# Cross-attention: the high/low split of the exponentials trails the exponential by one step, with the step schedule reordered

A Trainium2 kernel in raw Bass, reviewed for correctness before it was run.

## The reference

~~~python
import numpy as np
import jax
import jax.numpy as jnp
def _softmax(x, axis=-1):
    return jax.nn.softmax(x, axis=axis)
def _gelu(x):
    return jax.nn.gelu(x, approximate=True)
def _silu(x):
    return jax.nn.silu(x)
def _sigmoid(x):
    return jax.nn.sigmoid(x)
def _layernorm(x, axis=-1, eps=1e-05):
    m = jnp.mean(x, axis=axis, keepdims=True)
    v = jnp.var(x, axis=axis, keepdims=True)
    return (x - m) / jnp.sqrt(v + eps)
def _scatter_add(tgt, idx, src, axis=0):
    return tgt.at[idx].add(src)
def _segment_sum(src, seg, n):
    return jax.ops.segment_sum(src, seg, n)
kernel_name = 'mk_decoder_postln_d1_seqx_r8_80e7e4'
def setup_inputs(seed: int=0):
    np.random.seed(seed)
    _w = jnp.asarray
    def _rec_inputs():
        import jax
        import jax.numpy as jnp
        _rk = jax.random.key(seed)
        x = -0.0005207 + 1.001 * jax.random.normal(jax.random.fold_in(_rk, 1), (4, 256, 512), jnp.float32)
        _lenS = 256 - jax.random.randint(jax.random.fold_in(_rk, 7), (4,), 0, max(1, 256 // 4) + 1, jnp.int32)
        _lenS2 = 1601 - jax.random.randint(jax.random.fold_in(_rk, 8), (4,), 0, max(1, 1601 // 4) + 1, jnp.int32)
        _ctx_4096P = jax.random.normal(jax.random.fold_in(_rk, 11), (4, 16, 512), jnp.float32)
        _ctx_4096c = jax.random.dirichlet(jax.random.fold_in(_rk, 511), 0.3 * jnp.ones((16,), jnp.float32), (4, 1601))
        _ctx_4096t = jnp.einsum('bsk,bkd->bsd', _ctx_4096c, _ctx_4096P)
        _ctx_4096t = _ctx_4096t * jax.lax.rsqrt(jnp.mean(jnp.square(_ctx_4096t)) + 1e-12) * 0.953939
        ctx_4096 = -0.00010331 + 0.999899 * (_ctx_4096t + 0.3 * jax.random.normal(jax.random.fold_in(_rk, 611), (4, 1601, 512), jnp.float32))
        return (x, ctx_4096)
    x, ctx_4096 = _rec_inputs()
    def _L0_attn_setup():
        import jax, jax.numpy as jnp
        import numpy as np
        HIDDEN = 512
        N_HEADS = 32
        N_KV_HEADS = 8
        HEAD_DIM = 128
        ROPE_THETA = 10000.0
        Q_SIZE = N_HEADS * HEAD_DIM
        KV_SIZE = N_KV_HEADS * HEAD_DIM
        N_KV_GROUPS = N_HEADS // N_KV_HEADS
        SCALING = HEAD_DIM ** (-0.5)
        def _rope_cos_sin(T, dtype):
            inv_freq = 1.0 / ROPE_THETA ** (jnp.arange(0, HEAD_DIM, 2, dtype=jnp.float32) / HEAD_DIM)
            pos = jnp.arange(T, dtype=jnp.float32)
            freqs = jnp.einsum('t,f->tf', pos, inv_freq)
            emb = jnp.concatenate([freqs, freqs], axis=-1)
            return (jnp.cos(emb).astype(dtype), jnp.sin(emb).astype(dtype))
        def _rotate_half(x):
            x1, x2 = jnp.split(x, 2, axis=-1)
            return jnp.concatenate([-x2, x1], axis=-1)
        def _apply_rope(q, k, cos, sin):
            cos = cos[None, None]
            sin = sin[None, None]
            q = q * cos + _rotate_half(q) * sin
            k = k * cos + _rotate_half(k) * sin
            return (q, k)
        key = jax.random.key(seed)
        k1, k2, k3 = jax.random.split(key, 3)
        B, T = (2, 256)
        hidden_states = jax.random.normal(k1, (B, T, HIDDEN), dtype=jnp.float32)
        w_qkv = jax.random.normal(k2, (HIDDEN, Q_SIZE + 2 * KV_SIZE), dtype=jnp.float32) * HIDDEN ** (-0.5)
        w_o = jax.random.normal(k3, (Q_SIZE, HIDDEN), dtype=jnp.float32) * Q_SIZE ** (-0.5)
        return {'hidden_states': hidden_states, 'w_qkv': w_qkv, 'w_o': w_o}
    _L0_attn_all = _L0_attn_setup()
    _L0_attn_in = {k: v for k, v in _L0_attn_all.items() if k in ('w_qkv', 'w_o')}
    del _L0_attn_all
    def _L0_xattn_setup():
        import jax, jax.numpy as jnp
        import numpy as np
        B, Q, D = (8, 64, 512)
        CTX = 512
        H, KV, HD = (16, 4, 96)
        G = H // KV
        key = jax.random.key(seed)
        ks = jax.random.split(key, 6)
        s = 0.02
        return {'latents': jax.random.normal(ks[0], (B, Q, D), jnp.float32), 'context': jax.random.normal(ks[1], (B, CTX, D), jnp.float32), 'Wq': jax.random.normal(ks[2], (H * HD, D), jnp.float32) * s, 'Wk': jax.random.normal(ks[3], (KV * HD, D), jnp.float32) * s, 'Wv': jax.random.normal(ks[4], (KV * HD, D), jnp.float32) * s, 'Wo': jax.random.normal(ks[5], (D, H * HD), jnp.float32) * s}
    _L0_xattn_all = _L0_xattn_setup()
    _L0_xattn_in = {k: v for k, v in _L0_xattn_all.items() if k in ('Wq', 'Wk', 'Wv', 'Wo')}
    del _L0_xattn_all
    def _L0_ffn_setup():
        import jax, jax.numpy as jnp
        import numpy as np
        B_, S, D_IN, D_OUT = (4, 256, 512, 512)
        N, RANK, ALPHA = (8, 16, 32)
        SCALE = ALPHA / RANK
        key = jax.random.key(seed)
        kx, ka, kb, kw, kbias = jax.random.split(key, 5)
        x = jax.random.normal(kx, (B_, S, D_IN), dtype=jnp.float32)
        lora_A = jax.random.normal(ka, (N, RANK, D_IN), dtype=jnp.float32) * (1.0 / np.sqrt(D_IN))
        lora_B = jax.random.normal(kb, (N, D_OUT, RANK), dtype=jnp.float32) * (1.0 / np.sqrt(RANK))
        W = jax.random.normal(kw, (D_OUT, D_IN), dtype=jnp.float32) * (1.0 / np.sqrt(D_IN))
        bias = jax.random.normal(kbias, (D_OUT,), dtype=jnp.float32) * 0.01
        lora_weights = jnp.full((N,), 1.0 / N, dtype=jnp.float32)
        return {'x': x, 'lora_A': lora_A, 'lora_B': lora_B, 'W': W, 'bias': bias, 'lora_weights': lora_weights}
    _L0_ffn_all = _L0_ffn_setup()
    _L0_ffn_in = {k: v for k, v in _L0_ffn_all.items() if k in ('lora_A', 'lora_B', 'W', 'bias', 'lora_weights')}
    del _L0_ffn_all
    return {'x': x, 'ctx_4096': ctx_4096, 'L0_attn_w_qkv': _L0_attn_in['w_qkv'], 'L0_attn_w_o': _L0_attn_in['w_o'], 'L0_xattn_Wq': _L0_xattn_in['Wq'], 'L0_xattn_Wk': _L0_xattn_in['Wk'], 'L0_xattn_Wv': _L0_xattn_in['Wv'], 'L0_xattn_Wo': _L0_xattn_in['Wo'], 'L0_ffn_lora_A': _L0_ffn_in['lora_A'], 'L0_ffn_lora_B': _L0_ffn_in['lora_B'], 'L0_ffn_W': _L0_ffn_in['W'], 'L0_ffn_bias': _L0_ffn_in['bias'], 'L0_ffn_lora_weights': _L0_ffn_in['lora_weights']}
def reference(x, ctx_4096, L0_attn_w_qkv, L0_attn_w_o, L0_xattn_Wq, L0_xattn_Wk, L0_xattn_Wv, L0_xattn_Wo, L0_ffn_lora_A, L0_ffn_lora_B, L0_ffn_W, L0_ffn_bias, L0_ffn_lora_weights):
    import jax
    import jax.numpy as jnp
    def _L0_attn_ref(hidden_states, w_qkv, w_o):
        import jax, jax.numpy as jnp
        import numpy as np
        HIDDEN = 512
        N_HEADS = 32
        N_KV_HEADS = 8
        HEAD_DIM = 128
        ROPE_THETA = 10000.0
        Q_SIZE = N_HEADS * HEAD_DIM
        KV_SIZE = N_KV_HEADS * HEAD_DIM
        N_KV_GROUPS = N_HEADS // N_KV_HEADS
        SCALING = HEAD_DIM ** (-0.5)
        def _rope_cos_sin(T, dtype):
            inv_freq = 1.0 / ROPE_THETA ** (jnp.arange(0, HEAD_DIM, 2, dtype=jnp.float32) / HEAD_DIM)
            pos = jnp.arange(T, dtype=jnp.float32)
            freqs = jnp.einsum('t,f->tf', pos, inv_freq)
            emb = jnp.concatenate([freqs, freqs], axis=-1)
            return (jnp.cos(emb).astype(dtype), jnp.sin(emb).astype(dtype))
        def _rotate_half(x):
            x1, x2 = jnp.split(x, 2, axis=-1)
            return jnp.concatenate([-x2, x1], axis=-1)
        def _apply_rope(q, k, cos, sin):
            cos = cos[None, None]
            sin = sin[None, None]
            q = q * cos + _rotate_half(q) * sin
            k = k * cos + _rotate_half(k) * sin
            return (q, k)
        B, T, _ = hidden_states.shape
        qkv = hidden_states @ w_qkv
        q, k, v = jnp.split(qkv, [Q_SIZE, Q_SIZE + KV_SIZE], axis=-1)
        q = q.reshape(B, T, N_HEADS, HEAD_DIM).transpose(0, 2, 1, 3)
        k = k.reshape(B, T, N_KV_HEADS, HEAD_DIM).transpose(0, 2, 1, 3)
        v = v.reshape(B, T, N_KV_HEADS, HEAD_DIM).transpose(0, 2, 1, 3)
        cos, sin = _rope_cos_sin(T, q.dtype)
        q, k = _apply_rope(q, k, cos, sin)
        qg = q.reshape(B, N_KV_HEADS, N_KV_GROUPS, T, HEAD_DIM)
        att = jnp.einsum('bkgtd,bksd->bkgts', qg, k) * SCALING
        causal = jnp.tril(jnp.ones((T, T), dtype=bool))
        att = jnp.where(causal, att, -jnp.inf)
        att = jax.nn.softmax(att, axis=-1)
        y = jnp.einsum('bkgts,bksd->bkgtd', att, v)
        y = y.reshape(B, N_HEADS, T, HEAD_DIM).transpose(0, 2, 1, 3).reshape(B, T, Q_SIZE)
        return y @ w_o
    def _L0_xattn_ref(latents, context, Wq, Wk, Wv, Wo):
        import jax, jax.numpy as jnp
        import numpy as np
        B, Q, D = (8, 64, 512)
        CTX = 512
        H, KV, HD = (16, 4, 96)
        G = H // KV
        b, q_len, _ = latents.shape
        hidden = jnp.concatenate([context, latents], axis=1)
        s_len = hidden.shape[1]
        q = (latents @ Wq.T).reshape(b, q_len, H, HD)
        k = (hidden @ Wk.T).reshape(b, s_len, KV, HD)
        v = (hidden @ Wv.T).reshape(b, s_len, KV, HD)
        q = q.transpose(0, 2, 1, 3).reshape(b, KV, G, q_len, HD)
        k = k.transpose(0, 2, 1, 3)
        v = v.transpose(0, 2, 1, 3)
        scale = 1.0 / jnp.sqrt(jnp.asarray(HD, q.dtype))
        scores = jnp.einsum('bkgqd,bksd->bkgqs', q, k) * scale
        attn = jax.nn.softmax(scores.astype(jnp.float32), axis=-1).astype(q.dtype)
        out = jnp.einsum('bkgqs,bksd->bkgqd', attn, v)
        out = out.reshape(b, H, q_len, HD).transpose(0, 2, 1, 3).reshape(b, q_len, H * HD)
        return out @ Wo.T
    def _L0_ffn_ref(x, lora_A, lora_B, W, bias, lora_weights):
        import jax, jax.numpy as jnp
        import numpy as np
        B_, S, D_IN, D_OUT = (4, 256, 512, 512)
        N, RANK, ALPHA = (8, 16, 32)
        SCALE = ALPHA / RANK
        h = jnp.einsum('bsd,nrd->nbsr', x, lora_A)
        coef = (SCALE * lora_weights)[:, None, None]
        lora_out = jnp.einsum('nbsr,nor->bso', h, lora_B * coef)
        base = jnp.einsum('bsd,od->bso', x, W) + bias
        return base + lora_out
    x = _layernorm(x + _L0_attn_ref(x, L0_attn_w_qkv, L0_attn_w_o), axis=-1)
    x = _layernorm(x + _L0_xattn_ref(x, ctx_4096, L0_xattn_Wq, L0_xattn_Wk, L0_xattn_Wv, L0_xattn_Wo), axis=-1)
    x = _layernorm(x + _L0_ffn_ref(x, L0_ffn_lora_A, L0_ffn_lora_B, L0_ffn_W, L0_ffn_bias, L0_ffn_lora_weights), axis=-1)
    return x
_drawn_inputs = setup_inputs
def setup_inputs(seed=0):
    import zlib
    import numpy as np
    out = dict(_drawn_inputs(seed))
    spreads = {'L0_ffn_lora_weights': (0.125, 0.2)}
    factors = {'L0_xattn_Wq': 5.222, 'L0_xattn_Wk': 5.206, 'L0_ffn_bias': 8.0}
    for name, (base, spread) in spreads.items():
        noise = np.random.default_rng([zlib.crc32(name.encode()), seed]).standard_normal(out[name].shape)
        drawn = base * np.exp(spread * noise) if base else spread * noise
        out[name] = jnp.asarray(drawn.astype(out[name].dtype))
    for name, factor in factors.items():
        out[name] = (out[name] * factor).astype(out[name].dtype)
    return out
~~~

## The kernel before

This version passed the check below.

Parts that the change does not touch are left out, as marked.

~~~python
from contextlib import ExitStack
import concourse.bass as bass
import numpy as np
from concourse import mybir
F32 = mybir.dt.float32
F32R = mybir.dt.float32r
ALU = mybir.AluOpType
ACT = mybir.ActivationFunctionType
X = mybir.AxisListType.X
P = 128
BANK = 512
HI, LO = 0, 1
PARTS = ((HI, HI), (HI, LO), (LO, HI))
NEG = -1e30
B, T, D = 4, 256, 512
TOK = B * T
C = D // P
TILES = TOK // P
EPS = 1e-5
KVH, GRP, HD = 8, 4, 128
NHALF, HALF = 2, 512
SCALE_A = HD ** -0.5
FEAT_A = (GRP + 2) * HD
CTX, KV2, G2, HD2 = 1601, 4, 4, 96
H2 = KV2 * G2
CTXP = CTX + 1
S2 = CTXP + T
SCALE_B = HD2 ** -0.5
# ... lines 29 to 31 left out
ROWB = HD2
def f(ap):
    return ap.bitcast(F32)
class Sem:
    def __init__(self, nc, stack, name, per=0, start=0):
        self.sem, self.per, self.start = stack.enter_context(nc.semaphore(name)), per, start
    def at(self, g, k):
        return g * self.per + (k + self.start)
TILE_V, TILE_K = GRP + 1, GRP
ROPED = (TILE_K, *range(GRP))
UNITS = 2 * B
# ... lines 43 to 63 left out
RINGED = ("proj", "vtr", "max", "row", "wo")
def self_attention(nc, x_t, x_rows, w_qkv, w_o, cos_t, sin_t, mask, eye, acc):
# ... lines 66 to 70 left out
    NR = len(ROPED)
    with ExitStack() as st:
        def sb(name, shape, dt=F32):
            return st.enter_context(nc.sbuf_tensor(name, shape, dt))
# ... lines 75 to 98 left out
        ring = [st.enter_context(nc.psum_tensor(f"a_ring{i}", [P, BANK], F32)) for i in range(2)]
        ps_s = [st.enter_context(nc.psum_tensor(f"a_s{i}", [P, 2 * BANK], F32)) for i in range(2)]
        ps_o = st.enter_context(nc.psum_tensor("a_o", [P, BANK], F32))
        ps_l = st.enter_context(nc.psum_tensor("a_l", [P, BANK], F32))
# ... lines 103 to 162 left out
        def _(pe):
# ... lines 164 to 204 left out
            def shift_row(step, g):
# ... lines 206 to 211 left out
                mm.then_inc(full.sem, 1)
            def scores(u, g):
                b, hp = u // 2, u % 2
                q0, heads = (b % 2) * T, slice(1 + 2 * hp, 3 + 2 * hp)
                pe.wait_ge(row_made.sem, row_made.at(g, u + 1))
                pe.wait_ge(exp_done.sem, exp_done.at(g, u - 1))
                s = ps_s[u % 2]
                for kt in range(2):
# ... lines 220 to 227 left out
            def values(u, g):
                b = u // 2
                pe.wait_ge(v_lo.sem, v_lo.at(g, b // 2 + 1))
                pe.wait_ge(p_hi.sem, p_hi.at(g, u + 1))
                pe.wait_ge(p_lo.sem, p_lo.at(g, u + 1))
                pe.wait_ge(y_made.sem, y_made.at(g, u))
                late = [x[:].rearrange("p (h q) -> p h q", h=2)[:, :, P:T] for x in (ps_o, ps_l)]
# ... lines 235 to 239 left out
                for kt in range(2):
                    for m in (HI, LO):
                        mm = pe.matmul(late[1] if kt else ps_l[:], ones[:], pr[:, u % 2, m, 2 * T * kt:2 * T + T * kt],
                                       start=kt == 0 and m == HI, stop=kt == 1 and m == LO, skip_group_check=True)
                mm.then_inc(pv_done.sem, 1)
            def output(step, g):
                _, b, tt = step
# ... lines 247 to 268 left out
        def _(act):
            act.sem_inc(exp_done.sem, 2)
            for c in range(C):
                act.wait_ge(x_in.sem, 16 * C)
                act.activation(xt[:, HI, c, :], x_stage(c), ACT.Copy).then_inc(x_hi.sem, 1)
            def split_w(g):
                act.wait_ge(w_in.sem, w_in.at(g, 16))
                for c in range(C):
                    act.activation(w[:, HI, c, :], raw[:, c, :], ACT.Copy).then_inc(w_hi.sem, 1)
            split_w(0)
            def body(g, last):
                for step in sched:
# ... lines 281 to 284 left out
                    if kind == "proj" and arg[1] == TILE_V:
                        act.wait_ge(full.sem, full.at(g, k + 1))
                        act.activation(vt[:], bank[:], ACT.Copy).then_inc(vt_made.sem, 1)
                        if arg[0] == 0:
                            act.wait_ge(wo_in.sem, wo_in.at(g, 16))
                            for h in range(GRP):
                                act.activation(wo[:, HI, h, :], raw[:, h, 0:D], ACT.Copy).then_inc(wo_hi.sem, 1)
                    elif kind == "proj":
                        r = arg[0] * NR + ROPED.index(arg[1])
# ... lines 294 to 298 left out
                    elif kind == "vtr":
                        act.wait_ge(full.sem, full.at(g, k + 1))
                        act.activation(v[:, HI].rearrange("p t d -> p (t d)"), bank[:], ACT.Copy).then_inc(v_hi.sem, 1)
                    elif kind == "row":
                        act.wait_ge(full.sem, full.at(g, k + 1))
                        act.activation(row[:, arg[0] % 2, arg[1], :], bank[0:1, :], ACT.Copy).then_inc(row_made.sem, 1)
                    elif kind == "scores":
                        u = arg[0]
                        act.wait_ge(s_made.sem, s_made.at(g, u + 1))
                        act.wait_ge(p_lo.sem, p_lo.at(g, u - 1))
                        act.activation(pf[:, u % 2, :], ps_s[u % 2][:, 0:3 * T], ACT.Exp, scale=SCALE_A)\
                           .then_inc(exp_done.sem, 1)
                        act.wait_ge(masked.sem, masked.at(g, 2 * u + 2))
                        if u >= 2:
                            act.wait_ge(pv_done.sem, pv_done.at(g, u - 1))
                        act.activation(pr[:, u % 2, HI, :], pf[:, u % 2, :], ACT.Copy).then_inc(p_hi.sem, 1)
                        if u >= 4 and not last:
                            c = u - 4
                            act.wait_ge(full.sem, full.at(g, place[("proj", 1, ROPED[-1])] + 1))
                            act.wait_ge(w_in.sem, w_in.at(g + 1, 16))
                            act.activation(w[:, HI, c, :], raw[:, c, :], ACT.Copy).then_inc(w_hi.sem, 1)
            loop(act, body)
        @blk.vector
        def _(dve):
# ... lines 323 to 337 left out
            def body(g, last):
                for step in sched:
# ... lines 340 to 369 left out
                    elif kind == "scores":
                        u = arg[0]
                        dve.wait_ge(p_hi.sem, p_hi.at(g, u + 1))
                        dve.tensor_tensor(pr[:, u % 2, LO, :], pf[:, u % 2, :], f(pr[:, u % 2, HI, :]), ALU.subtract)\
                           .then_inc(p_lo.sem, 1)
                    elif kind == "pv":
                        u = arg[0]
                        b, hp = u // 2, u % 2
                        dve.wait_ge(pv_done.sem, pv_done.at(g, u + 1))
                        dve.reciprocal(rsum[:], ps_l[:]).then_inc(r_made.sem, 1)
                        dve.wait_ge(r_made.sem, r_made.at(g, u + 1))
# ... lines 381 to 393 left out
        def _(pool):
            pool.sem_inc(rope_lo.sem, 2)
            pool.sem_inc(y_lo.sem, 2)
            for c in range(C):
                pool.wait_ge(x_hi.sem, c + 1)
                pool.tensor_tensor(xt[:, LO, c, :], x_stage(c), f(xt[:, HI, c, :]), ALU.subtract).then_inc(x_lo.sem, 1)
            def split_w(g, c):
                pool.wait_ge(w_hi.sem, w_hi.at(g, c + 1))
                pool.tensor_tensor(w[:, LO, c, :], raw[:, c, :], f(w[:, HI, c, :]), ALU.subtract).then_inc(w_lo.sem, 1)
            for c in range(C):
                split_w(0, c)
# ... lines 405 to 408 left out
            def body(g, last):
                for step in sched:
# ... lines 411 to 425 left out
                    elif kind == "scores":
                        u = arg[0]
                        pool.wait_ge(exp_done.sem, exp_done.at(g, u + 1))
                        pool.sem_inc(held.sem, 1)
                        for i, blocks in enumerate((pf[:, u % 2, 0:2 * T].rearrange("p (h q) -> p h q", h=2)[:, :, 0:P],
# ... lines 431 to 433 left out
                        if u >= 4 and not last:
                            split_w(g + 1, u - 4)
                    elif kind == "pv":
                        u = arg[0]
                        b, hp = u // 2, u % 2
                        pool.wait_ge(y_hi.sem, y_hi.at(g, u + 1))
                        pool.tensor_tensor(y[:, b % 2, LO, 2 * hp:2 * hp + 2, :].rearrange("p h q -> p (h q)"),
                                           yf[:, u % 2, :],
                                           f(y[:, b % 2, HI, 2 * hp:2 * hp + 2, :].rearrange("p h q -> p (h q)")),
                                           ALU.subtract).then_inc(y_lo.sem, 1)
            loop(pool, body)
def between(nc, eye, wq, acc, x1_dram, x1t_dram, q_dram):
    with ExitStack() as st:
        def sb(name, shape, dt=F32):
            return st.enter_context(nc.sbuf_tensor(name, shape, dt))
        def sem(name, start=0):
            return Sem(nc, st, name, 0, start).sem
        idf = sb("m_idf", [P, P])
        stats, mv = sb("m_stats", [P, TILES, 6]), sb("m_mv", [P, TILES, 2])
# ... lines 453 to 458 left out
        ps_t = [st.enter_context(nc.psum_tensor(f"m_t{i}", [P, BANK], F32)) for i in range(2)]
        ps_q = [st.enter_context(nc.psum_tensor(f"m_q{i}", [P, BANK], F32)) for i in range(4)]
# ... lines 461 to 513 left out
        def _(act):
            act.wait_ge(eps_done, 1)
            act.activation(std[:], mv[:, :, 1], ACT.Sqrt).then_inc(std_done, 1)
            for c in range(C):
                act.wait_ge(w_in, 16 * C)
                act.activation(w[:, HI, c, :], wraw[:, c, :], ACT.Copy).then_inc(w_hi, 1)
            for t in range(TILES):
                act.wait_ge(turned, t + 1)
                act.activation(x1t[:, :, t * P:(t + 1) * P], ps_t[t % 2][:].rearrange("p (c t) -> p c t", c=C), ACT.Copy)\
                   .then_inc(xt_f, 1)
            for k, (h, n) in enumerate(steps):
                act.wait_ge(q_full, k + 1)
                if k >= 4:
                    act.wait_ge(q_out[k % 4], 32 * (k // 4))
                act.activation(q[:, k % 4, HI, :], ps_q[k % 4][0:HD2, :], ACT.Copy).then_inc(q_hi, 1)
        @blk.vector
        def _(dve):
# ... lines 531 to 540 left out
            for t in range(TILES):
                dve.tensor_scalar(acc[:, t, :], acc[:, t, :], mv[:, t, 0:1], rstd[:, t:t + 1], ALU.subtract, ALU.mult)\
                   .then_inc(x1_done, 1)
            for t in range(TILES):
# ... lines 545 to 547 left out
                dve.wait_ge(xt_hi, t + 1)
                dve.tensor_tensor(xt[:, LO, :, at], x1t[:, :, at], f(xt[:, HI, :, at]), ALU.subtract).then_inc(xt_lo, 1)
            for k, (h, n) in enumerate(steps):
                dve.wait_ge(q_hi, k + 1)
                dve.tensor_tensor(q[:, k % 4, LO, :], ps_q[k % 4][0:HD2, :], f(q[:, k % 4, HI, :]), ALU.subtract)\
                   .then_inc(q_lo, 1)
        @blk.gpsimd
        def _(pool):
            for c in range(C):
                pool.wait_ge(w_hi, c + 1)
                pool.tensor_tensor(w[:, LO, c, :], wraw[:, c, :], f(w[:, HI, c, :]), ALU.subtract).then_inc(w_lo, 1)
CH = 256
CHUNKS = [(i * CH, CH) for i in range(6)] + [(6 * CH, S2 - 6 * CH)]
CHMAX = CHUNKS[-1][1]
TILES_OF_CHUNK = [[2 * i, 2 * i + 1] for i in range(6)] + [[14, 12, 13]]
GROUPS = 2 * KV2
PAIRS = (NT2 + 1) // 2
STEPS = GROUPS * PAIRS
MAXW = ((0, 2 * BANK), (2 * BANK, S2 - 2 * BANK))
def projections():
    s = []
    for j in range(len(CHUNKS)):
        s += [("k", j, kv) for kv in range(KV2)] + [("v", j, t) for t in TILES_OF_CHUNK[j]]
    return s
def schedule_b():
    s = []
    proj = projections()
    last_v = [p for p in proj if p[0] == "v" and p[1] == len(CHUNKS) - 1]
    s += [("proj", k) for k, p in enumerate(proj) if p not in last_v]
    maxes = [("max", 0, i) for i in range(8)]
    for p in last_v:
        s += maxes[:2] + [("proj", proj.index(p))]
        maxes = maxes[2:]
    s += maxes + [("row", 0)]
    for k in range(STEPS):
        g, j = divmod(k, PAIRS)
        more = g + 1 < GROUPS
        if more and j == 0:
            s += [("max", g + 1, 0)]
        if more and j == PAIRS - 1:
            s += [("row", g + 1)]
        s += [("scores", k)]
        if more and j < PAIRS - 1:
            s += [("max", g + 1, j + 1)]
        if k >= 2:
            s += [("pv", k - 2)]
        if g and j == 3:
            s += [("sums", g - 1)]
        if g and j == 4:
            s += [("spread", g - 1)]
    return s + [("pv", STEPS - 2), ("pv", STEPS - 1), ("sums", GROUPS - 1), ("spread", GROUPS - 1)]
def cross_attention(nc, ctx_t, wk, wv, eye, x1t_dram, q_dram, y_dram):
    sched = schedule_b()
    proj = projections()
    NP = len(proj)
    NCH = len(CHUNKS)
    with ExitStack() as st:
        def sb(name, shape, dt=F32):
            return st.enter_context(nc.sbuf_tensor(name, shape, dt))
        def sem(name, per=0, start=0):
            return Sem(nc, st, name, per, start)
        kt = sb("b_kt", [ROWB + 1, 2, KV2, S2], F32R)
        v = sb("b_v", [P, 2, NT2, KV2, HD2 + 1], F32R)
        w_k, w_v = sb("b_wk", [P, 2, C, KV2 * HD2], F32R), sb("b_wv", [P, 2, C, KV2 * HD2], F32R)
        q = sb("b_q", [ROWB + 1, 2, 2, G2 * T], F32R)
        hraw = sb("b_hraw", [P, C, CHMAX])
        hid = sb("b_hid", [P, 2, 2, C, CHMAX], F32R)
        pf = sb("b_pf", [P, 2, 2 * BANK])
        pr = sb("b_pr", [P, 2, 2, 2 * BANK], F32R)
        o = sb("b_o", [HD2 + 1, BANK])
        yf = sb("b_yf", [HD2, BANK])
        y = sb("b_y", [HD2, 2, BANK], F32R)
# ... lines 620 to 623 left out
        ps_s = [st.enter_context(nc.psum_tensor(f"b_s{i}", [P, 2 * BANK], F32)) for i in range(2)]
        ps_m = st.enter_context(nc.psum_tensor("b_m", [P, 2 * BANK], F32))
        ps_o = st.enter_context(nc.psum_tensor("b_o_ps", [P, BANK], F32))
        ps_x = st.enter_context(nc.psum_tensor("b_x", [P, BANK], F32))
# ... lines 628 to 632 left out
        full, kv_hi, kv_lo = sem("b_full", NP), sem("b_kv_hi", NP), sem("b_kv_lo", NP)
        m_full, mx_made = sem("b_m_full", 8 * GROUPS), sem("b_mx_made", 8 * GROUPS, 1)
        neg_made, row_full, row_made = sem("b_neg_made", GROUPS), sem("b_row_full", GROUPS), sem("b_row_made", GROUPS)
        s_made, exp_done = sem("b_s_made", STEPS, 40), sem("b_exp_done", STEPS, 2)
        p_hi, p_lo, pv_done = sem("b_p_hi", STEPS), sem("b_p_lo", STEPS, 2), sem("b_pv_done", STEPS)
        o_out, sums, recips, spread = sem("b_o_out", GROUPS, 1), sem("b_sums", GROUPS), sem("b_recips", GROUPS), sem("b_spread", GROUPS)
        y_made, y_hi, y_lo = sem("b_y_made", GROUPS, 1), sem("b_y_hi", GROUPS), sem("b_y_lo", GROUPS, 1)
        y_out = sem("b_y_out", 16 * GROUPS, 16)
        held = sem("b_held")
        blk = st.enter_context(nc.Block())
        def bank_of(k):
            s = ps_s[(k % 4) // 2]
            return s[:, (k % 2) * BANK:(k % 2 + 1) * BANK]
        def keys_of(k):
            j = k % PAIRS
            return [(i, 2 * j + i) for i in range(2) if 2 * j + i < NT2]
        def shape_of(k):
            tiles = keys_of(k)
            return KT2[tiles[-1][1]][1], BANK * len(tiles)
        def w_stage(c):
            n = KV2 * HD2
            return pf[:].rearrange("p a b -> p (a b)")[:, c * n:(c + 1) * n]
        def split_hidden(act, b, j):
            n = CHUNKS[j][1]
            act.wait_ge(h_in.sem, h_in.at(b, 16 * (j + 1) + (16 if j == NCH - 1 else 0)))
            if j >= 2:
                act.wait_ge(full.sem, full.at(b, max(k for k, p in enumerate(proj) if p[1] == j - 2) + 1))
            act.activation(hid[:, j % 2, HI, :, 0:n], hraw[:, :, 0:n], ACT.Copy).then_inc(h_hi.sem, 1)
        @blk.sync
        def _(sp):
            sp.dma_start(idf[:], eye).then_inc(eye_in.sem, 16)
            for i, src in enumerate((wk, wv)):
                if i:
                    sp.wait_ge(w_lo.sem, C)
                sp.dma_start(pf[:].rearrange("p a b -> p (a b)")[:, 0:C * KV2 * HD2], src).then_inc(w_in.sem, 16)
            for b in range(B):
                for j, (c0, n) in enumerate(CHUNKS):
                    sp.wait_ge(h_lo.sem, h_lo.at(b, j * C))
                    own = min(n, CTXP - c0)
                    sp.dma_start(hraw[:, :, 0:own],
                                 ctx_t[b, :, :, c0:c0 + own]).then_inc(h_in.sem, 16)
                    if own < n:
                        sp.dma_start(hraw[:, :, own:n], x1t_dram[:, :, b * T:(b + 1) * T]).then_inc(h_in.sem, 16)
                for kv in range(2):
                    sp.wait_ge(s_made.sem, s_made.at(b, (kv - 1) * 2 * PAIRS))
                    sp.dma_start(f(q[0:HD2, kv]), q_dram[b, kv].rearrange("d r h t -> d r (h t)"))\
                      .then_inc(q_in[kv].sem, 16)
                for g in range(GROUPS):
                    sp.wait_ge(y_lo.sem, y_lo.at(b, g + 1))
                    sp.wait_ge(y_hi.sem, y_hi.at(b, g + 1))
                    sp.dma_start(y_dram[:, :, 2 * g:2 * g + 2, b * T:(b + 1) * T],
                                 f(y[:]).rearrange("d r (h t) -> d r h t", h=2)).then_inc(y_out.sem, 16)
                    if g in (1, 3):
                        kv = (g - 1) // 2 + 2
                        sp.wait_ge(s_made.sem, s_made.at(b, (g + 1) * PAIRS))
                        sp.dma_start(f(q[0:HD2, kv % 2]),
                                     q_dram[b, kv].rearrange("d r h t -> d r (h t)"))\
                          .then_inc(q_in[kv % 2].sem, 16)
            sp.wait_ge(y_out.sem, y_out.at(B - 1, 16 * GROUPS))
        @blk.tensor
        def _(pe):
# ... lines 694 to 696 left out
            def project(k, b):
# ... lines 698 to 704 left out
                else:
                    pe.wait_ge(exp_done.sem, exp_done.at(b, 0))
                bank, s = bank_of(k), 0
                for c in range(C):
                    for a, m in PARTS:
# ... lines 710 to 712 left out
                        else:
                            t0, rows = KT2[i]
                            mm = pe.matmul(bank[0:rows, 0:KV2 * HD2], hid[:, j % 2, a, c, t0 - c0:t0 - c0 + rows],
                                           w_v[:, m, c, :], start=s == 0, stop=s == 3 * C - 1)
                        s += 1
                mm.then_inc(full.sem, 1)
            def coarse(g, i, b):
                kv, hp = divmod(g, 2)
                t, half = divmod(i, 2)
                if g == 0 and i == 0:
                    pe.wait_ge(kv_hi.sem, kv_hi.at(b, proj.index(("k", NCH - 1, KV2 - 1)) + 1))
                if hp == 0 and i == 0:
                    pe.wait_ge(q_in[kv % 2].sem, q_in[kv % 2].at(b, 16 * (kv // 2 + 1)))
                pe.wait_ge(mx_made.sem, mx_made.at(b, 8 * g + i))
# ... lines 727 to 731 left out
            def shift_row(g, b):
# ... lines 733 to 738 left out
                mm.then_inc(row_full.sem, 1)
            def scores(k, b):
                g = k // PAIRS
                kv, hp = divmod(g, 2)
                if k == 0:
                    pe.wait_ge(kv_lo.sem, kv_lo.at(b, NP))
                if k % PAIRS == 0:
                    pe.wait_ge(row_made.sem, row_made.at(b, g + 1))
                pe.wait_ge(exp_done.sem, exp_done.at(b, k - 1))
                for i, t in keys_of(k):
                    t0, rows = KT2[t]
                    for s, (a, m) in enumerate(PARTS):
                        mm = pe.matmul(ps_s[k % 2][0:rows, i * BANK:(i + 1) * BANK], kt[:, a, kv, t0:t0 + rows],
                                       q[:, kv % 2, m, hp * BANK:(hp + 1) * BANK], start=s == 0, stop=s == 2)
                mm.then_inc(s_made.sem, 1)
            def values(k, b):
                g, j = divmod(k, PAIRS)
                pe.wait_ge(p_hi.sem, p_hi.at(b, k + 1))
                pe.wait_ge(p_lo.sem, p_lo.at(b, k + 1))
                if j == 0:
                    pe.wait_ge(o_out.sem, o_out.at(b, g))
                for i, t in keys_of(k):
                    rows = KT2[t][1]
                    for s, (a, m) in enumerate(PARTS):
                        mm = pe.matmul(ps_o[0:HD2 + 1, :], v[0:rows, a, t, g // 2, :],
                                       pr[0:rows, k % 2, m, i * BANK:(i + 1) * BANK],
                                       start=t == 0 and s == 0, stop=t == NT2 - 1 and s == 2)
                mm.then_inc(pv_done.sem, 1)
            def sum_columns(g, b):
                pe.wait_ge(o_out.sem, o_out.at(b, g + 1))
                pe.wait_ge(row_made.sem, row_made.at(b, min(g + 2, GROUPS)))
                pe.sem_inc(held.sem, 1)
                for t in range(4):
                    mm = pe.transpose(ps_x[:, t:t + 1], o[HD2:HD2 + 1, t * P:(t + 1) * P], idf[HD2:HD2 + 1, HD2:HD2 + 1])
                mm.then_inc(sums.sem, 1)
            def spread_recips(g, b):
                pe.wait_ge(recips.sem, recips.at(b, g + 1))
                for t in range(4):
                    mm = pe.matmul(ps_x[0:HD2, t * P:(t + 1) * P], rec[:, t:t + 1].to_broadcast([P, HD2]), idf[:],
                                   start=True, stop=True)
                mm.then_inc(spread.sem, 1)
            with pe.Fori(0, B) as b:
                for kind, *arg in sched:
                    {"proj": project, "max": coarse, "row": shift_row, "scores": scores, "pv": values,
                     "sums": sum_columns, "spread": spread_recips}[kind](*arg, b)
        @blk.scalar
        def _(act):
            act.sem_inc(exp_done.sem, 2)
            act.sem_inc(o_out.sem, 1)
            for i, wt in enumerate((w_k, w_v)):
                act.wait_ge(w_in.sem, 16 * (i + 1))
                for c in range(C):
                    act.activation(wt[:, HI, c, :], w_stage(c), ACT.Copy).then_inc(w_hi.sem, 1)
            with act.Fori(0, B) as b:
                for kind, *arg in sched:
                    if kind == "proj":
                        k = arg[0]
                        what, j, i = proj[k]
                        c0, n = CHUNKS[j]
                        if (what, i) == ("k", 0):
                            if j == 0:
                                split_hidden(act, b, 0)
                            if j + 1 < NCH:
                                split_hidden(act, b, j + 1)
                        act.wait_ge(full.sem, full.at(b, k + 1))
                        if what == "k":
                            act.activation(kt[0:HD2, HI, i, c0:c0 + n], bank_of(k)[0:HD2, 0:n], ACT.Copy).then_inc(kv_hi.sem, 1)
                        else:
                            rows = KT2[i][1]
                            act.activation(v[0:rows, HI, i, :, 0:HD2],
                                           bank_of(k)[0:rows, 0:KV2 * HD2].rearrange("p (h d) -> p h d", h=KV2), ACT.Copy)\
                               .then_inc(kv_hi.sem, 1)
                    elif kind == "row":
                        g = arg[0]
                        kv, hp = divmod(g, 2)
                        act.wait_ge(row_full.sem, row_full.at(b, g + 1))
                        act.activation(q[ROWB:ROWB + 1, kv % 2, HI, hp * BANK:(hp + 1) * BANK], ps_x[0:1, :], ACT.Copy)\
                           .then_inc(row_made.sem, 1)
                    elif kind == "scores":
                        k = arg[0]
                        rows, n = shape_of(k)
                        act.wait_ge(s_made.sem, s_made.at(b, k + 1))
                        act.wait_ge(p_lo.sem, p_lo.at(b, k - 1))
                        act.activation(pf[0:rows, k % 2, 0:n], ps_s[k % 2][0:rows, 0:n], ACT.Exp, scale=SCALE_B)\
                           .then_inc(exp_done.sem, 1)
                        act.wait_ge(exp_done.sem, exp_done.at(b, k + 1))
                        if k >= 2:
                            act.wait_ge(pv_done.sem, pv_done.at(b, k - 1))
                        act.activation(pr[0:rows, k % 2, HI, 0:n], pf[0:rows, k % 2, 0:n], ACT.Copy).then_inc(p_hi.sem, 1)
                    elif kind == "pv" and arg[0] % PAIRS == PAIRS - 1:
                        k = arg[0]
                        g = k // PAIRS
                        act.wait_ge(pv_done.sem, pv_done.at(b, k + 1))
                        act.wait_ge(y_made.sem, y_made.at(b, g))
                        act.activation(o[:], ps_o[0:HD2 + 1, :], ACT.Copy).then_inc(o_out.sem, 1)
        @blk.vector
        def _(dve):
            dve.sem_inc(mx_made.sem, 1)
            dve.sem_inc(p_lo.sem, 2)
            dve.sem_inc(y_made.sem, 1)
            for ap, value in ((v[:, HI, :, :, HD2], 1.0), (v[:, LO, :, :, HD2], 0.0), (kt[ROWB:ROWB + 1, HI], 1.0),
                              (kt[ROWB:ROWB + 1, LO], 0.0), (q[ROWB:ROWB + 1, 0, LO], 0.0), (q[ROWB:ROWB + 1, 1, LO], 0.0)):
                dve.memset(f(ap), value).then_inc(const_made.sem, 1)
            dve.wait_ge(eye_in.sem, 16)
            dve.tensor_copy(idr[:], idf[:]).then_inc(const_made.sem, 2)
            with dve.Fori(0, B) as b:
                for kind, *arg in sched:
                    if kind == "proj":
                        k = arg[0]
                        what, j, i = proj[k]
                        c0, n = CHUNKS[j]
                        dve.wait_ge(kv_hi.sem, kv_hi.at(b, k + 1))
                        if what == "k":
                            dve.tensor_tensor(kt[0:HD2, LO, i, c0:c0 + n], bank_of(k)[0:HD2, 0:n],
                                              f(kt[0:HD2, HI, i, c0:c0 + n]), ALU.subtract).then_inc(kv_lo.sem, 1)
                        else:
                            rows = KT2[i][1]
                            dve.tensor_tensor(v[0:rows, LO, i, :, 0:HD2],
                                              bank_of(k)[0:rows, 0:KV2 * HD2].rearrange("p (h d) -> p h d", h=KV2),
                                              f(v[0:rows, HI, i, :, 0:HD2]), ALU.subtract).then_inc(kv_lo.sem, 1)
                    elif kind == "max":
                        g, i = arg
                        t, half = divmod(i, 2)
                        dve.wait_ge(m_full.sem, m_full.at(b, 8 * g + i + 1))
                        dve.reduce_max(mx[:, g % 2, t, half:half + 1], ps_m[:, 0:MAXW[half][1]], X).then_inc(mx_made.sem, 1)
                        if i == 7:
                            dve.wait_ge(mx_made.sem, mx_made.at(b, 8 * g + 8))
                            dve.reduce_max(neg[:, g % 2, :], mx[:, g % 2], X, negate=True).then_inc(neg_made.sem, 1)
                    elif kind == "scores":
                        k = arg[0]
                        rows, n = shape_of(k)
                        dve.wait_ge(p_hi.sem, p_hi.at(b, k + 1))
                        dve.tensor_tensor(pr[0:rows, k % 2, LO, 0:n], pf[0:rows, k % 2, 0:n], f(pr[0:rows, k % 2, HI, 0:n]),
                                          ALU.subtract).then_inc(p_lo.sem, 1)
                    elif kind == "sums":
                        g = arg[0]
                        dve.wait_ge(sums.sem, sums.at(b, g + 1))
                        dve.reciprocal(rec[:], ps_x[:, 0:4]).then_inc(recips.sem, 1)
                    elif kind == "spread":
                        g = arg[0]
                        dve.wait_ge(spread.sem, spread.at(b, g + 1))
                        dve.wait_ge(y_lo.sem, y_lo.at(b, g))
                        dve.tensor_tensor(yf[:], ps_x[0:HD2, :], o[0:HD2, :], ALU.mult).then_inc(y_made.sem, 1)
                        dve.wait_ge(y_made.sem, y_made.at(b, g + 1))
                        dve.wait_ge(y_out.sem, y_out.at(b, 16 * g))
                        dve.tensor_copy(y[:, HI, :], yf[:]).then_inc(y_hi.sem, 1)
        @blk.gpsimd
        def _(pool):
            pool.sem_inc(h_lo.sem, 1)
            pool.sem_inc(y_lo.sem, 1)
            pool.sem_inc(s_made.sem, 40)
            pool.sem_inc(y_out.sem, 16)
            for i, wt in enumerate((w_k, w_v)):
                for c in range(C):
                    pool.wait_ge(w_hi.sem, i * C + c + 1)
                    pool.tensor_tensor(wt[:, LO, c, :], w_stage(c), f(wt[:, HI, c, :]), ALU.subtract).then_inc(w_lo.sem, 1)
            with pool.Fori(0, B) as b:
                for j, (c0, n) in enumerate(CHUNKS):
                    pool.wait_ge(h_hi.sem, h_hi.at(b, j + 1))
                    for c in range(C):
                        pool.tensor_tensor(hid[:, j % 2, LO, c, 0:n], hraw[:, c, 0:n], f(hid[:, j % 2, HI, c, 0:n]),
                                           ALU.subtract).then_inc(h_lo.sem, 1)
                for g in range(GROUPS):
                    pool.wait_ge(y_hi.sem, y_hi.at(b, g + 1))
                    pool.tensor_tensor(y[:, LO, :], yf[:], f(y[:, HI, :]), ALU.subtract).then_inc(y_lo.sem, 1)
def finish(nc, wo, w_t, lora_a, lora_bt, lora_w, bias, eye, x1_dram, y_dram, out_dram):
    NRK = 128
    ALPHA_OVER_RANK = 2.0
    with ExitStack() as st:
        def sb(name, shape, dt=F32):
            return st.enter_context(nc.sbuf_tensor(name, shape, dt))
        def sem(name):
            return st.enter_context(nc.semaphore(name))
# ... lines 912 to 923 left out
        ps_w = [st.enter_context(nc.psum_tensor(f"c_w{i}", [P, BANK], F32)) for i in range(2)]
        ps_y = [st.enter_context(nc.psum_tensor(f"c_y{i}", [P, BANK], F32)) for i in range(2)]
        ps_t, ps_f = (st.enter_context(nc.psum_tensor(f"c_{k}_ps", [P, BANK], F32)) for k in "tf")
# ... lines 927 to 1009 left out
        def _(act):
            for h in range(H2):
                act.wait_ge(wo_in, 16 * (h // 4 + 1))
                act.activation(wo_s[:, HI, h, :], woraw[:, h % 4, :], ACT.Copy).then_inc(wo_hi, 1)
            for c in range(C):
                act.wait_ge(w_sum, c + 1)
                act.activation(ws[:, HI, c, :], wt[:, c, :], ACT.Copy).then_inc(w_hi, 1)
            for i, (t, which) in enumerate(norms):
                act.wait_ge(eps_done, i + 1)
                act.activation(std[:, i % 2:i % 2 + 1], mv[:, i % 2, 1:2], ACT.Sqrt).then_inc(std_done, 1)
                if which == 0:
                    act.wait_ge(turned, t + 1)
                    if t:
                        act.wait_ge(f_full, t)
                    act.activation(x2t[:, HI, :], ps_t[:], ACT.Copy).then_inc(t_hi, 1)
        @blk.vector
        def _(dve):
# ... lines 1027 to 1033 left out
            for i, (t, which) in enumerate(norms):
# ... lines 1035 to 1039 left out
                else:
                    dve.wait_ge(turned, t + 1)
                    dve.tensor_tensor(x2[:, t % 2, :], x2[:, t % 2, :], bias_s[:], ALU.add).then_inc(biased, 1)
                    dve.wait_ge(t_hi, t + 1)
                    dve.tensor_tensor(x2t[:, LO, :], ps_t[:], f(x2t[:, HI, :]), ALU.subtract).then_inc(t_lo, 1)
                    dve.wait_ge(f_full, t + 1)
                    dve.wait_ge(biased, t + 1)
# ... lines 1047 to 1058 left out
                dve.wait_ge(rstd_done, i + 1)
                dve.tensor_scalar(row, row, mv[:, s, 0:1], rstd[:, s:s + 1], ALU.subtract, ALU.mult).then_inc(normed, 1)
        @blk.gpsimd
        def _(pool):
            for h in range(H2):
                pool.wait_ge(wo_hi, h + 1)
                pool.tensor_tensor(wo_s[:, LO, h, :], woraw[:, h % 4, :], f(wo_s[:, HI, h, :]), ALU.subtract).then_inc(wo_lo, 1)
            for c in range(C):
                pool.wait_ge(w_hi, c + 1)
                pool.tensor_tensor(ws[:, LO, c, :], wt[:, c, :], f(ws[:, HI, c, :]), ALU.subtract).then_inc(w_lo, 1)
def program(nc, x_t, x_rows, w_qkv, w_o, cos_t, sin_t, mask, eye, ctx_t, wq, wk, wv, wo2, w_t, lora_a, lora_bt,
            lora_w, bias, out):
    x1_dram = nc.dram_tensor("x1_rows", [P, TILES, D], F32).ap()
    x1t_dram = nc.dram_tensor("x1_t", [P, C, TOK], F32).ap()
    q_dram = nc.dram_tensor("queries", [B, KV2, HD2, 2, G2, T], F32).ap()
    y_dram = nc.dram_tensor("attended", [HD2, 2, H2, TOK], F32).ap()
    with ExitStack() as st:
        acc = st.enter_context(nc.sbuf_tensor("acc", [P, TILES, D], F32))
# ... lines 1077 to 1080 left out
def kernel(x, ctx_4096, L0_attn_w_qkv, L0_attn_w_o, L0_xattn_Wq, L0_xattn_Wk, L0_xattn_Wv, L0_xattn_Wo,
# ... lines 1082 to 1097 left out
    arrays = {
# ... lines 1099 to 1102 left out
        "cos_t": np.tile(np.concatenate([cos, cos]), (1, HALF // T)),
        "sin_t": np.tile(np.concatenate([-sin, sin]), (1, HALF // T)),
# ... lines 1105 to 1119 left out
    aps = {k: nc.dram_tensor(f"in_{k}", a.shape, mybir.dt.from_np(a.dtype), kind="ExternalInput").ap()
           for k, a in arrays.items()}
    out = nc.dram_tensor("out_0", (TOK, D), F32, kind="ExternalOutput").ap()
# ... lines 1123 to 1126 left out
~~~

## The change

The change software-pipelines the inner loop of cross-attention. ScalarE used to wait for its own Exp and then copy the high part at once; now the high part of step k-1 is made just before the Exp of step k, and VectorE subtracts the low part one step later too. TensorE issues `scores` first, then the shift row and the value product, and the coarse maximum last. A closing `split` entry drains the last step before the final two value products.

~~~diff
--- before.py
+++ after.py
@@ -583,20 +583,20 @@
         g, j = divmod(k, PAIRS)
         more = g + 1 < GROUPS
         if more and j == 0:
             s += [("max", g + 1, 0)]
+        s += [("scores", k)]
         if more and j == PAIRS - 1:
             s += [("row", g + 1)]
-        s += [("scores", k)]
+        if k >= 2:
+            s += [("pv", k - 2)]
         if more and j < PAIRS - 1:
             s += [("max", g + 1, j + 1)]
-        if k >= 2:
-            s += [("pv", k - 2)]
         if g and j == 3:
             s += [("sums", g - 1)]
         if g and j == 4:
             s += [("spread", g - 1)]
-    return s + [("pv", STEPS - 2), ("pv", STEPS - 1), ("sums", GROUPS - 1), ("spread", GROUPS - 1)]
+    return s + [("split", STEPS - 1), ("pv", STEPS - 2), ("pv", STEPS - 1), ("sums", GROUPS - 1), ("spread", GROUPS - 1)]
 def cross_attention(nc, ctx_t, wk, wv, eye, x1t_dram, q_dram, y_dram):
     sched = schedule_b()
     proj = projections()
     NP = len(proj)
@@ -651,8 +651,19 @@
             return KT2[tiles[-1][1]][1], BANK * len(tiles)
         def w_stage(c):
             n = KV2 * HD2
             return pf[:].rearrange("p a b -> p (a b)")[:, c * n:(c + 1) * n]
+        def high_part(act, b, k):
+            rows, n = shape_of(k)
+            act.wait_ge(exp_done.sem, exp_done.at(b, k + 1))
+            if k >= 2:
+                act.wait_ge(pv_done.sem, pv_done.at(b, k - 1))
+            act.activation(pr[0:rows, k % 2, HI, 0:n], pf[0:rows, k % 2, 0:n], ACT.Copy).then_inc(p_hi.sem, 1)
+        def low_part(dve, b, k):
+            rows, n = shape_of(k)
+            dve.wait_ge(p_hi.sem, p_hi.at(b, k + 1))
+            dve.tensor_tensor(pr[0:rows, k % 2, LO, 0:n], pf[0:rows, k % 2, 0:n], f(pr[0:rows, k % 2, HI, 0:n]),
+                              ALU.subtract).then_inc(p_lo.sem, 1)
         def split_hidden(act, b, j):
             n = CHUNKS[j][1]
             act.wait_ge(h_in.sem, h_in.at(b, 16 * (j + 1) + (16 if j == NCH - 1 else 0)))
             if j >= 2:
@@ -778,8 +789,10 @@
                                    start=True, stop=True)
                 mm.then_inc(spread.sem, 1)
             with pe.Fori(0, B) as b:
                 for kind, *arg in sched:
+                    if kind == "split":
+                        continue
                     {"proj": project, "max": coarse, "row": shift_row, "scores": scores, "pv": values,
                      "sums": sum_columns, "spread": spread_recips}[kind](*arg, b)
         @blk.scalar
         def _(act):
@@ -815,17 +828,17 @@
                         act.activation(q[ROWB:ROWB + 1, kv % 2, HI, hp * BANK:(hp + 1) * BANK], ps_x[0:1, :], ACT.Copy)\
                            .then_inc(row_made.sem, 1)
                     elif kind == "scores":
                         k = arg[0]
+                        if k:
+                            high_part(act, b, k - 1)
                         rows, n = shape_of(k)
                         act.wait_ge(s_made.sem, s_made.at(b, k + 1))
                         act.wait_ge(p_lo.sem, p_lo.at(b, k - 1))
                         act.activation(pf[0:rows, k % 2, 0:n], ps_s[k % 2][0:rows, 0:n], ACT.Exp, scale=SCALE_B)\
                            .then_inc(exp_done.sem, 1)
-                        act.wait_ge(exp_done.sem, exp_done.at(b, k + 1))
-                        if k >= 2:
-                            act.wait_ge(pv_done.sem, pv_done.at(b, k - 1))
-                        act.activation(pr[0:rows, k % 2, HI, 0:n], pf[0:rows, k % 2, 0:n], ACT.Copy).then_inc(p_hi.sem, 1)
+                    elif kind == "split":
+                        high_part(act, b, arg[0])
                     elif kind == "pv" and arg[0] % PAIRS == PAIRS - 1:
                         k = arg[0]
                         g = k // PAIRS
                         act.wait_ge(pv_done.sem, pv_done.at(b, k + 1))
@@ -863,14 +876,10 @@
                         dve.reduce_max(mx[:, g % 2, t, half:half + 1], ps_m[:, 0:MAXW[half][1]], X).then_inc(mx_made.sem, 1)
                         if i == 7:
                             dve.wait_ge(mx_made.sem, mx_made.at(b, 8 * g + 8))
                             dve.reduce_max(neg[:, g % 2, :], mx[:, g % 2], X, negate=True).then_inc(neg_made.sem, 1)
-                    elif kind == "scores":
-                        k = arg[0]
-                        rows, n = shape_of(k)
-                        dve.wait_ge(p_hi.sem, p_hi.at(b, k + 1))
-                        dve.tensor_tensor(pr[0:rows, k % 2, LO, 0:n], pf[0:rows, k % 2, 0:n], f(pr[0:rows, k % 2, HI, 0:n]),
-                                          ALU.subtract).then_inc(p_lo.sem, 1)
+                    elif kind == "scores" and arg[0] or kind == "split":
+                        low_part(dve, b, arg[0] - (kind == "scores"))
                     elif kind == "sums":
                         g = arg[0]
                         dve.wait_ge(sums.sem, sums.at(b, g + 1))
                         dve.reciprocal(rec[:], ps_x[:, 0:4]).then_inc(recips.sem, 1)
~~~

## The check

The check is the build for the chip, then a run in the instruction-level simulator with its race detector on. The run must end, and the outputs must be finite and agree with the reference within bounds. The ways it can end:

A. it passes
B. a data race: two accesses to the same memory (SBUF, PSUM or DRAM) that nothing orders, a PSUM bank conflict among them
C. a semaphore race: a wait that different increments can meet, or an increment or clear that is not ordered with a wait and can change what the wait sees
D. deadlock or hang: instructions wait on each other for ever, whether the build finds the cycle, the simulator stops, or the run times out
E. NaN or inf turns up in an output or on the way
F. wrong values: finite, but they differ from the reference by more than the check allows
G. a read of memory that was never written or still holds another tile's data, or an access out of bounds
H. the build refuses the kernel: no space, an operand or instruction that the hardware rules do not allow, or a check of the builder such as low-precision accumulation
I. the chip stops the program with an error

## The review, before the run

Sizes: S2 = 1602 + 256 = 1858, so there are 15 key tiles. PAIRS = 8, GROUPS = 8 and STEPS = 64. The loop over b makes 4 trips.

**Increments per trip.** ScalarE calls `high_part` for k-1 at `scores` 1..63 and for 63 at `split`, giving 64 `p_hi`. VectorE's test `kind == "scores" and arg[0] or kind == "split"` is false at k = 0. Otherwise it calls `low_part` with `arg[0] - (kind == "scores")`, which is 0..62 and then 63, giving 64 `p_lo`. Both match the per-trip stride STEPS. TensorE skips `split`. GpSimd does not walk `sched`.

**pf, two slots.** Exp k overwrites the slot of k-2. It waits `p_lo.at(b, k - 1)`, which with start 2 means low parts 0..k-2 are done. Low k-2 follows high k-2 through `p_hi`, so both readers have finished. Across trips, k = 0 needs low 62 of the previous trip and k = 1 needs low 63; the thresholds 64b+1 and 64b+2 say exactly that. In the first trip, the staged weights in pf are read before the projections that lead to `s_made`.

**Exp to Copy on ScalarE.** The read-after-write is still guarded by `act.wait_ge(exp_done.sem, exp_done.at(b, k + 1))`. Only ScalarE raises that semaphore.

**pr, two slots.** High k waits `pv_done.at(b, k - 1)`, so pv k-2, the last reader of that slot, is done. Low k is ordered behind it by `p_hi`. For k = 0 and 1 there is no wait, but ScalarE's own `pv` 63 branch waited for all 64 value products of the previous trip.

**ps_s.** Scores k waits for Exp k-2, which finished reading that pair of banks. The first four projections of the next trip wait `exp_done.at(b, 0)`, which covers all 64 Exps. No bank is shared in flight, so the bank-by-quadrant collision described in the Trainium skill's PSUM page does not arise.

**Deadlock.** At step k:
- TensorE's scores k needs Exp k-2 (ScalarE step k-2).
- TensorE's pv k-2 needs high and low k-2, both in step k-1 of their engines.
- ScalarE's high k-1 needs pv k-3 (TensorE step k-1).
- ScalarE's Exp k needs scores k, the first item of TensorE's step apart from max(g+1,0), and low k-2 (VectorE step k-1).
- VectorE's low k-1 needs high k-1, which ScalarE makes before Exp k.

None of these edges points to a later step, and none closes a cycle inside a step.

**Group boundaries.** max(g+1,7) is reduced in step 8g+6, so `neg` is ready for row(g+1) in step 8g+7. ScalarE copies that row after Exp 8g+7, whose scores TensorE issued before the row. Scores 8g+8 then waits for `row_made`. The evacuation of `ps_o` sits in step 8g+9, after high 8g+7 (made in step 8g+8). pv 8g+8 in step 8g+10 waits for `o_out`.

**Tail.** `split` 63 needs pv 61, which is in step 63. It precedes pv 62 and pv 63, then sums and spread. This closes.

**ps_x.** Row, sums and spread keep their relative order. `sum_columns` still waits `row_made`. The neg reduction that row(g+1) uses follows VectorE's spread(g-1) in VectorE's order.

**q.** The row written for group g+1 was last read by group g-3. The reloads keep their `s_made` thresholds; the load for coarse(4,0) depends on spread(1) in step 20 and is needed in step 24.

**kt and v in the next trip.** ScalarE has passed `s_made` 64 and `pv_done` 64 before it rewrites them.

**Shapes and numerics.** `shape_of` takes the split's own k, so the 65-row, 512-column step 7 of each group keeps its extent. Every element that is read was written by the same step's Exp. The arithmetic is unchanged.

The least trusted place is `shift_row`, whose waits are not shown and which now runs after `scores`. Its inputs are ready no later than before, and its output is still awaited by both users.

Chances: A 0.91, B 0.03, C 0.01, D 0.03, E 0.003, F 0.007, G 0.005, H 0.004, I 0.001.

Forecast: A

## The result

The version passed the check.

## Which parts matter

Each of these was run through the same check:

- the change without its part at lines 587 to 593 (from `if more and j == PAIRS - 1:`) of the kernel before: passed the check
- the change without its part at lines 824 to 872 (from `act.wait_ge(exp_done.sem, exp_done.at(b, k + 1))`) of the kernel before: failed with a data race ("RaceCondition: Single-core race (core 0) / WRITE(b_pr) without proper synchronization with prior op WRITE(b_pr) which is Activation instruction #558, but this WRITE is only synchronized with Activation instructions through #557. / Prior Instruction I-6288 : ACT Activation wait:S[b_exp_done]>=R[Activation_tmp_6285] out=[dt.float32r@b_pr_set:[[4096, 128], [1, 1024]]] in=[dt.float32@b_pf_set:[[2048, 128], [1, 1024]], 0, 1, 0] func=ActivationFunctionType.Copy  update:S[b_p_hi]++1")

## Why

The change holds because each wait that orders the two-slot buffers kept its threshold. The work also moved as whole units: the high copy on ScalarE, the low subtraction on VectorE, and one drain entry.

**The hand-over of the split.** ScalarE makes high part k-1 at `scores` k through `if k: high_part(act, b, k - 1)`, and makes 63 at `split`. VectorE takes 0 to 62 and then 63 through `arg[0] - (kind == "scores")`. Each trip therefore raises `p_hi` and `p_lo` 64 times, which is STEPS.

The failing run decides this place. It restored lines 824 to 872, which hold the old copy on ScalarE and the old subtraction on VectorE, but kept the new `if k:` call. ScalarE then copied high part k in step k and again in step k+1, giving 127 `p_hi` per trip. The second copy repeats the waits of the first, `exp_done` and from step 2 on `pv_done`, which are already met, so those waits do not order it behind the first.

The report shows this shape. Both accesses are writes of `b_pr`. The earlier one is Activation #558, a Copy that waits on `b_exp_done`, and the later one is ordered only through #557. That fits the Exp being #557 and the first duplicate being step 0, although the report names neither the step nor the engine of the later write; in the code, ScalarE alone writes the high half of `pr`. So the leading call and the old copy exclude each other.

**pf, two slots.** Exp k waits `p_lo.at(b, k - 1)`, which is 64b + k + 1. With the start of 2, that value means low part k-2 is done. Low k-2 waited for high k-2, so both readers of the slot are finished. A threshold one lower would let Exp overwrite pf under the subtraction (not run).

**pr, two slots.** High k waits `pv_done.at(b, k - 1)`. Value product k-2 had itself waited `p_hi` and `p_lo` of k-2, so this one wait covers the earlier reader and both earlier writers. Steps 0 and 1 have no such wait. In a later trip they are covered because ScalarE's `pv` 63 branch waited for all 64 `pv_done` of the trip before.

**Exp to Copy on ScalarE.** `high_part` still begins with `exp_done.at(b, k + 1)`. The failing run shows that the detector does not take program order on ScalarE as ordering, so dropping this wait should be reported too (not run).

**The drain.** `("split", STEPS - 1)` stands before `("pv", STEPS - 2)` and `("pv", STEPS - 1)`. Suppose it came after both. In ScalarE's order the wait for `pv_done` 64 in the `pv` 63 branch would come first, and high 63 behind it. TensorE's `values(63)` would wait for `p_hi` 64, so each would wait for the other for ever (not run). TensorE needs the `continue`, since its table has no `split`.

**The reordered schedule.** The run with lines 587 to 593 restored passed. Issuing `scores` ahead of the row, and the value product ahead of the coarse maximum, is therefore not needed to pass the check; `scores` precedes the value product in both orders. In both orders the high and low parts that value product k-2 waits for are made by the other engines in their step k-1.

**Not settled.** No run removed a single wait, so the need for each threshold is read from code only. The bodies of `coarse` and `shift_row` are partly left out. No run shows whether the pipelining saves time.

## On a chip

The pass says nothing about speed. The SBUF page of the Trainium skill says a VectorE instruction with two SBUF inputs, as the low part is, contends with a GpSimd instruction that reads SBUF, so the real overlap has to be measured on a chip. From the code, Exp k and scores k+1 use different `ps_s` tensors, and scores k+2 waits for Exp k through `exp_done`, so no PSUM collision is expected there; no chip run is shown.

## The review in hindsight

The forecast was right. What decided it was the count of `high_part` and `low_part` calls ("0..62 and then 63") together with the step-by-step dependency list, which showed that value product k-2 needs nothing that the other engines make after their step k-1. The failing run bears out the importance of the count: with the old copy left in, high parts are made twice.

One gap is small but real. For pr, the review argued from "the last reader of that slot" and did not state that the earlier writer on the same engine is ordered too. The failing run was, by the reading above, also a write after a write on ScalarE, though between two copies of one step. The code does cover it, because `values` waits `p_hi.at(b, k + 1)` before it raises `pv_done`, but that link should have been written out.

The least trusted place, `shift_row` after `scores`, caused no failure in either order.

## What to carry to other kernels

When a stage is moved one step later, count its calls over a whole trip: a skipped first, a drained last, and no copy of the old call left in place. The run with the old copy left in failed with two unordered writes from one engine.
For each slot, check that the wait before a write covers the earlier writer as well as the earlier reader, even when both writes are on the same engine.
Place the drain entry before the first consumer of the last step in every engine's order, and test the reordering apart from the lag, since here the check passed with the old order put back and failed with the old copy left in.
